# A change to a kernel

A Trainium2 kernel in Tile. Each change is traced through the code before it is run; then its result is given, and at the end why.

## The inputs

From the reference program:

~~~python
kernel_name = 'mk_seq_postln_d2_jaxref_r8_07a1cf'
~~~

The reference program's inputs, by name, type and shape:

~~~text
L0_attn_x: float32 [2, 1024, 128]
L0_attn_mask: bool [256, 256]
L0_attn_Wq: float32 [128, 128]
L0_attn_Wk: float32 [128, 128]
L0_attn_Wv: float32 [128, 128]
L0_attn_Wout: float32 [128, 128]
L0_ffn_wqkv: float32 [2, 128, 1536]
L0_ffn_q_scale: float32 [2, 64]
L0_ffn_k_scale: float32 [2, 64]
L0_ffn_wo: float32 [2, 512, 128]
L0_ffn_ln_g: float32 [2, 128]
L0_ffn_ln_b: float32 [2, 128]
L0_ffn_w1: float32 [2, 128, 682]
L0_ffn_b1: float32 [2, 682]
L0_ffn_w2: float32 [2, 341, 128]
L0_ffn_b2: float32 [2, 128]
L1_attn_Wq: float32 [2, 128, 128]
L1_attn_Wk: float32 [128, 128]
L1_attn_Wv: float32 [128, 128]
L1_attn_Wo: float32 [128, 256]
L1_ffn_gate_w: float32 [128, 8]
L1_ffn_fc_w: float32 [8, 128, 512]
L1_ffn_proj_w: float32 [8, 512, 128]
~~~

## The kernel

This version passes the check below. Parts that the changes do not touch are left out, as marked.

~~~python
from contextlib import ExitStack
import concourse.bass as bass
import concourse.tile as tile
from concourse import mybir
from concourse._compat import with_exitstack
F32 = mybir.dt.float32
AF = mybir.ActivationFunctionType
ALU = mybir.AluOpType
AX = mybir.AxisListType
P = 128
B = 2
T = 1024
D = 128
# ... lines 14 to 23 left out
E = 8
REGION = 32
ROWS = B * T
GROUPS = 4
SOON = 3
PARTS = (9, 8, 22)
TILES = sum(PARTS)
W = D + 16
C_ALL = C_DUMP + TILES
@with_exitstack
def transformer_kernel(ctx: ExitStack, tc: tile.TileContext, a, out):
# ... lines 35 to 42 left out
    for b, hf in blocks:
        x[b, hf] = xp.tile([P, NT, D], F32, tag=f"x{b}{hf}", name=f"x0_{b}{hf}")
    for hf in range(NBLK):
# ... lines 46 to 49 left out
    for n, w in enumerate(("Wq", "Wk", "Wv", "Wout")):
        nc.scalar.dma_start(wa[:, n, :], a[w])
    for hf in range(NBLK):
# ... lines 53 to 70 left out
        st = sp.tile([P, n, 6], F32, tag="ln_st", name="ln_st")
# ... lines 72 to 88 left out
    AHEAD = 7
    def first_attention(pool, pool2, psm, loads):
# ... lines 91 to 131 left out
        def spread(u):
# ... lines 133 to 141 left out
            for hf, q in enumerate((qa, qb)):
# ... lines 143 to 157 left out
        def max_score(m, h, j):
# ... lines 159 to 161 left out
            qt, kh, head = h // 4, h // 2 % 2, h % 2 + 2 * j
            s = ring("s_max")
            nc.tensor.matmul(
                s, q[32 * head : 32 * head + 32, qt * P : (qt + 1) * P],
                k[32 * head : 32 * head + 32, kh * 512 : (kh + 1) * 512],
# ... lines 167 to 169 left out
            return lambda: nc.vector.reduce_max(mx[:, head, qt, kh : kh + 1], s, axis=AX.X)
        def max_row(m):
            nm = pool2.tile([P, 16], F32, tag="nm", name=f"nm{m}")
            nc.vector.tensor_reduce(
                nm, mxs.pop(m).rearrange("p h t k -> p (h t) k"), AX.X, ALU.max, negate=True
            )
            nms[m] = nm
        def max_shift(m):
            ps = ring("ps_nm")
            nc.tensor.transpose(ps[:16, :P], nms.pop(m), ident)
# ... lines 180 to 185 left out
        def exp_score(m, h, j):
            q, k = qs[m], kts[m // 2 % 3]
            kt, head = h // 2, (h + AHEAD + 1) % 2 + 2 * j
# ... lines 189 to 191 left out
            nc.tensor.matmul(
                s, k[32 * head : 32 * head + 32, kt * P : (kt + 1) * P],
                q[32 * head : 32 * head + 32, :], start=True, stop=True,
            )
            pr = prs[m, kt]
            return lambda: nc.scalar.activation(pr[:, head, :], s, AF.Exp)
        def values(m, kt):
# ... lines 199 to 201 left out
            pr = prs.pop((m, kt))
# ... lines 203 to 207 left out
            if kt == 7:
                avs[m] = pool2.tile([P, 512], F32, tag="av", name="av")
                nc.scalar.copy(avs[m], accs.pop(m))
        def divide(m):
            b, g = divmod(m // 2, 4)
            qh = m % 2
            av = avs.pop(m)
# ... lines 215 to 251 left out
        def at(step, f, *args):
            also.setdefault(step, []).append((f, args))
        prepares = [(prepare_x, 0), (prepare_x, 1)]
        prepares += [(project, hf, n) for n in range(2) for hf in range(2)]
        for u in range(1, UNITS // 2):
            at(32 * u - 12, spread, u)
        for i, (f, *args) in enumerate(prepares):
            at(16 * 8 - 28 + 2 * i, f, 1, *args)
        for hf in range(2):
            at(16 * 8 + 4 + 2 * hf, prepare_values, 1, hf)
        for m in range(UNITS):
            at(16 * m + 16, max_row, m)
            at(16 * m + 17, max_shift, m)
            at(LATE + 16 * m + 21, divide, m)
            if m % 8 == 7:
                for hf in range(2):
                    at(LATE + 16 * m + 23 + hf, finish_z, m // 8, hf)
                    at(LATE + 16 * m + 25 + hf, finish_out, m // 8, hf)
        for i, load in enumerate(loads):
            at(24 + 2 * i, load)
# ... lines 272 to 274 left out
        for hf in range(2):
# ... lines 276 to 287 left out
        while i < len(stream) or due or also:
            t = stream[i][0] if i < len(stream) else 10 ** 6
            for group in (4, 3):
                part = stream[i : i + group]
                i += len(part)
                for consume in [f(*args) for _, f, *args in part]:
                    consume()
            t = stream[i][0] if i < len(stream) else 10 ** 6
            while due and due[0][0] <= t:
                _, m, kt = due.pop(0)
# ... lines 298 to 300 left out
            last = due[0][0] if due else 10 ** 6
            for step in sorted(also):
                if step <= min(t, last):
                    for f, args in also.pop(step):
                        f(*args)
    HID = 341
    CH = [(0, 128), (128, 128), (256, 85)]
    def load_local(pool, layer, dma):
# ... lines 309 to 312 left out
        ):
            stays = layer == 1 and name not in ("wqkv", "wo", "sc")
            w[name] = (wl if stays else pool).tile(shape, F32, tag=f"{name}{layer}", name=f"{name}_{layer}")
        dma(w["wqkv"], a["wqkv"][layer])
        for n, s in enumerate(("q_scale", "k_scale")):
            row = a[s][layer : layer + 1, :]
            dma(w["sc"][:, 0, n, :], row.to_broadcast([P, 64]))
            dma(w["sc"][:, 1, n, 0:32], row[:, 32:64].to_broadcast([P, 32]))
            dma(w["sc"][:, 1, n, 32:64], row[:, 0:32].to_broadcast([P, 32]))
        dma(w["wo"], a["wo"][layer].rearrange("(c p) d -> p c d", p=P))
        dma(w["w1"], a["w1"][layer])
        for c, (c0, m) in enumerate(CH):
            dma(w["w2"][:m, c, :], a["w2"][layer, c0 : c0 + m, :])
            for n in range(2):
                dma(
                    w["b1"][:m, n, c : c + 1],
                    a["b1"][layer, n * HID + c0 : n * HID + c0 + m].unsqueeze(1),
                )
        dma(w["b2"], a["b2"][layer : layer + 1, :].to_broadcast([P, D]))
# ... lines 332 to 338 stand in the diff
            sh = single("ps_sh")[:, :256].rearrange("p (t d) -> p t d", d=64)
            nc.tensor.matmul(sh, shift, x1[:, :, 64:128], start=True, stop=False)
            nc.tensor.matmul(sh[:, 1:4, :], carry, x1[:, 0:3, 64:128], start=False, stop=(hf == 0))
            if hf:
                nc.tensor.matmul(
                    sh[:, 0, :], carry, lasts[layer, b], start=False, stop=True
                )
# ... lines 346 to 351 stand in the diff
            ffs[layer, b, hf] = {"h": h, "ln": norm_factors(h, NT)}
        def ff_norm(layer, b, hf):
            f = ffs[layer, b, hf]
            norm_apply(f["h"], f["h"], f["ln"], NT)
        def ff_turn(layer, b, hf):
# ... lines 357 to 363 stand in the diff
            f["hnT"], f["xb2"], f["mts"] = hnT, xb2, []
        def ff_in(layer, b, hf, c):
            f, w = ffs[layer, b, hf], ws[layer]
            c0, m = CH[c]
            ps = double("ps_w1")
            for n in range(2):
                nc.tensor.matmul(
# ... lines 371 to 379 stand in the diff
            f["mts"].append(mt)
        def ff_out(layer, b, hf):
            f, w = ffs[layer, b, hf], ws[layer]
            ps = single("ps_w2")
            for i in range(NT):
                for c, (c0, m) in enumerate(CH):
                    nc.tensor.matmul(
                        ps[:, i * P : (i + 1) * P], f["mts"][c][:m, i * P : (i + 1) * P],
                        w["w2"][:m, c, :], start=(c == 0), stop=(c == 2),
                    )
            f["ps"] = ps
        def ff_add(layer, b, hf):
            f = ffs.pop((layer, b, hf))
# ... lines 393 to 399 stand in the diff
        factors = norm_factors(y, NT)
        def normed():
            xn = xp.tile([P, NT, D], F32, tag=f"x{b}{hf}", name=f"x2_{b}{hf}")
            norm_apply(xn, y, factors, NT)
            x[b, hf] = xn
        return normed
    def local_layers(pool, pool2, psl, ws, tab):
        def double(name):
            return psl.tile([P, 1024], F32, tag="d", bufs=3, name=name)
        def single(name):
            return psl.tile([P, 512], F32, tag="s", bufs=2, name=name)
        x_in = dict(x)
        tabls = []
        for layer in range(2):
            tabl = tab if layer else pool.tile([P, 8, 2, 2, 64], F32, name="tabl0")
            nc.gpsimd.tensor_mul(
                tabl.rearrange("p t a b d -> p t (a b d)"),
                tab.rearrange("p t a b d -> p t (a b d)"),
                ws[layer]["sc"].rearrange("p a b d -> p (a b d)").unsqueeze(1).to_broadcast([P, 8, 256]),
# ... lines 419 to 425 left out
            vbufs.append(v)
        for n in range(VB):
            vhbufs.append(pool.tile([P, 8, 65], F32, name=f"vh{n}"))
        N = 32
        tiles = [(layer, b, t) for layer in range(2) for t in range(8) for b in range(B)]
        hTs, x1s, lasts, st = {}, {}, {}, [{} for _ in range(N)]
        def head(layer, b, hf):
            xb = x[b, hf]
            hT = pool2.tile([P, 513], F32, tag="hT", name="hT", bufs=4)
            ps = single("ps_hT")
            transpose_tiles(ps, lambda i: xb[:, i, :], NT)
            nc.scalar.copy(hT[0:64, 0:512], ps[0:64, :])
            nc.vector.tensor_copy(hT[64:128, 1:513], ps[64:128, :])
            if hf == 0:
                nc.gpsimd.memset(hT[64:128, 0:1], 0.0)
            else:
# ... lines 442 to 448 stand in the diff
            normed = last_sum(x_in, b, hf)
            normed()
        def project(n):
            layer, b, t = tiles[n]
            s, w = st[n], ws[layer]
            s["hT"] = hTs[layer, b, t // NT][:, t % NT * P : (t % NT + 1) * P]
            ps = double("ps_qk2")
            for k in (1, 0):
                nc.tensor.matmul(
                    ps[:, k * 512 : (k + 1) * 512], s["hT"], w["wqkv"][:, k * 512 : (k + 1) * 512],
                    start=True, stop=True,
                )
            s["raw"] = pool2.tile([P, 1024], F32, tag="raw", name="raw", bufs=2)
            for k in (1, 0):
                nc.scalar.copy(s["raw"][:, k * 512 : (k + 1) * 512], ps[:, k * 512 : (k + 1) * 512])
        def rotate(n):
# ... lines 465 to 480 left out
        def squares(n):
            nc.scalar.activation(st[n]["sq"], st[n].pop("raw"), AF.Square)
        def project_v(n):
            layer, b, t = tiles[n]
            s = st[n]
            ps = single("ps_v2")
            nc.tensor.matmul(ps, s["hT"], ws[layer]["wqkv"][:, 1024:1536], start=True, stop=True)
            s["v"], s["vh"] = vbufs[n % VB], vhbufs[n % VB]
            s["v_ps"] = ps
        def keep_v(n):
            layer, b, t = tiles[n]
            s = st[n]
            nc.scalar.copy(s["v"][:, :, 0:64], s.pop("v_ps").rearrange("p (h d) -> p h d", d=64))
# ... lines 494 to 498 left out
        def factors(n):
            s = st[n]
            rn = s["rn"] = pool2.tile([P, 16], F32, tag="rn", name="rn", bufs=5)
            nc.vector.reduce_sum(rn, s.pop("sq").rearrange("p (h d) -> p h d", d=64), axis=AX.X)
            nc.gpsimd.tensor_scalar_max(rn, rn, 1e-24)
            nc.gpsimd.tensor_tensor(rn, rn, neghalf.to_broadcast([P, 16]), ALU.pow)
        def rotate_sum(n):
            s = st[n]
            rot = s["rot"] = s["t1"].rearrange("p n h d -> p (n h d)")
            nc.vector.tensor_add(rot, rot, s.pop("t2").rearrange("p n h d -> p (n h d)"))
# ... lines 509 to 512 left out
        def transpose_qk(n):
            layer, b, t = tiles[n]
            s = st[n]
            ps = double("ps_rot")
# ... lines 517 to 528 left out
        def scores(n):
            layer, b, t = tiles[n]
            s = st[n]
            ps = double("ps_sim")
# ... lines 533 to 554 left out
        def exps(n, ks):
            s = st[n]
            for k in ks:
                head = 2 * (k % 4) + k // 4
                nc.scalar.activation(
                    s["pm"][:, k, :], s["pm"][:, k, :], AF.Exp,
                    scale=s["rn"][:, head : head + 1], bias=s["nb"][:, k : k + 1],
                )
        def transpose_p(n):
            s = st[n]
            ps = double("ps_pT")
# ... lines 566 to 568 left out
        def outputs(n):
            s = st[n]
            ps = s["po"] = double("ps_o")
# ... lines 572 to 580 left out
        def divide(n):
            s = st[n]
            po = s.pop("po").rearrange("p (r x) -> p r x", r=2)[:, :, :260].rearrange(
# ... lines 584 to 592 left out
        def transpose_o(n):
            s = st[n]
            ps = single("ps_oT")
# ... lines 596 to 598 left out
        def add_out(n):
            layer, b, t = tiles[n]
            s = st[n]
            ps = single("ps_wo")
            for c in range(4):
                nc.tensor.matmul(
                    ps[:, :D], s["oT"][:, c, :], ws[layer]["wo"][:, c, :], start=(c == 0), stop=(c == 3)
                )
            s["wo_ps"] = ps
        def add_x(n):
            layer, b, t = tiles[n]
            nc.vector.tensor_add(
                x1s[layer, b, t // NT][:, t % NT, :], st[n].pop("wo_ps")[:, :D],
                x_at[layer, b, t // NT][:, t % NT, :],
            )
        x_at = {(0, b, hf): x[b, hf] for b in range(B) for hf in range(NBLK)}
        early, turns, late = {}, {}, {}
        def at(when, step, f, *args):
            when.setdefault(step, []).append((f, args))
        def do(when, step):
            for f, args in when.pop(step, ()):
                f(*args)
        def next_head(layer, b, hf):
            x_at[layer, b, hf] = x[b, hf]
            head(layer, b, hf)
        for layer in range(2):
            for hf in range(2 - layer):
                for b in range(B):
# ... lines 627 to 636 stand in the diff
                        at(turns, last + 10, next_head, 1, b, hf)
                    else:
                        at(early, last + 10, last_norm, b, hf)
        for hf in range(NBLK):
            for b in range(B):
                head(0, b, hf)
        def run(f, n, *args):
            if 0 <= n < N:
                f(n, *args)
        for step in range(N + 6):
            run(keys_before, step - 2)
            run(factors, step - 1)
            run(rotate_sum, step - 1)
            run(scale_k, step - 1)
            run(add_x, step - 6)
            do(early, step)
            run(transpose_qk, step - 2)
            run(transpose_p, step - 4)
            do(turns, step)
# ... lines 656 to 667 left out
            do(late, step)
        assert not early and not turns and not late
        return x_in, x1s, lasts
    def second_attention(pool, pool2, poolf, single, double, route, wc, woc, cs, ws, left):
        N = 16
        tiles = [(b, t) for t in range(8) for b in range(B)]
        kTs = {b: pool.tile([P, T], F32, name=f"kTc{b}") for b in range(B)}
        vs = {b: pool.tile([P, 8, D], F32, name=f"vc{b}") for b in range(B)}
        xTs, ys, st = {}, {}, [{} for _ in range(N)]
        def head(b, hf):
            ps = single("ps_xTc")
# ... lines 679 to 682 left out
        def project(n):
            b, t = tiles[n]
            hf, i = divmod(t, NT)
            ps = st[n]["ps"] = single("ps_qkv")
# ... lines 687 to 689 left out
        def rotate(n):
            b, t = tiles[n]
            s = st[n]
            ps = s.pop("ps")
# ... lines 694 to 696 left out
            for k, o in enumerate((t1, t2)):
# ... lines 698 to 705 left out
        def transpose_qk(n):
            b, t = tiles[n]
            s = st[n]
            ps = single("ps_rotc")
# ... lines 710 to 715 left out
        def scores(n):
# ... lines 717 to 720 left out
            for k in range(2):
                ps = double("ps_sc")
# ... lines 723 to 728 left out
        def exps(n):
# ... lines 730 to 735 left out
            for k, ps in enumerate(s.pop("sc")):
                nc.vector.tensor_add(ps[:, n_k - P : n_k], ps[:, n_k - P : n_k], causal)
                nc.vector.tensor_reduce(nmx[:, k : k + 1], ps[:, :n_k], AX.X, ALU.max, negate=True)
                nc.scalar.activation(
                    s["pc"][:, k, :n_k], ps[:, :n_k], AF.Exp,
                    bias=nmx[:, k : k + 1], accum_out=s["sums"][:, k : k + 1],
                )
        def transpose_p(n):
# ... lines 744 to 746 left out
            for k0 in range(0, t + 1, 2):
                k1 = min(k0 + 2, t + 1)
                ps = single("ps_pTc")
# ... lines 750 to 757 left out
        def outputs(n):
            b, t = tiles[n]
            s = st[n]
            ot = single("ps_oc")
# ... lines 762 to 768 left out
        def add_out(n):
# ... lines 770 to 772 left out
            ps = single("ps_woc")
            for k in range(2):
                nc.tensor.matmul(
                    ps[:, k * P : (k + 1) * P], s["oT"][:, k, :], woc[:, k, :], start=True, stop=True
                )
            nc.vector.reciprocal(s["sums"], s["sums"])
            y = ys[b, hf][:, i, :]
            nc.vector.scalar_tensor_tensor(
                y, ps[:, :P], s["sums"][:, 0:1], x[b, hf][:, i, :], ALU.mult, ALU.add
            )
            nc.vector.scalar_tensor_tensor(
                y, ps[:, P:256], s["sums"][:, 1:2], y, ALU.mult, ALU.add
            )
        def run(f, n, *args):
            if 0 <= n < N:
                f(n, *args)
        def pair(f, p, *args):
            if 0 <= p < N // 2:
                f(p, *args)
        def group(f, g, *args):
# ... lines 793 to 802 stand in the diff
            for f, args in when.pop(step, ()):
                f(*args)
# ... lines 805 to 822 stand in the diff
            p, odd = divmod(step - 6, 2)
            end = step >= N + 2
            run(project, step)
            run(transpose_p, step - 3)
            run(rotate, step)
            run(transpose_qk, step - 1)
            do(early, step)
            if odd:
                pair(route.norm, p)
            if not odd and p % 2 == 0 and not end:
                group(route.ranks, p // 2 - 1)
# ... lines 834 to 862 stand in the diff
            for step in range(FF_STEPS, N + 5):
                one(step, run_experts)
# ... lines 865 to 871 stand in the diff
            self.pool, self.pool2, self.single, self.gate, self.xs = pool, pool2, single, gate, xs
            self.base = pool.tile([P, E], F32, name="base")
            nc.vector.tensor_copy(self.base, cst[:, C_REG : C_REG + E])
            self.tabs = {}
            self.used = pool.tile([P, E + 1], F32, name="used")
            nc.vector.memset(self.used[:, :E], 0.0)
# ... lines 878 to 894 stand in the diff
            st6 = sp.tile([P, B, 6], F32, tag="r_st", name="r_st")
            mv = s["mv"] = sp.tile([P, B, 2], F32, tag="r_mv", name="r_mv")
            rs = s["rs"] = sp.tile([P, B], F32, tag="r_rs", name="r_rs")
            for b in range(B):
                nc.vector.bn_stats(st6[:, b, :], ys[b])
            for b in range(B):
                nc.vector.bn_aggr(mv[:, b, :], st6[:, b, :])
            nc.gpsimd.tensor_scalar_add(rs, mv[:, :, 1], EPS)
            nc.gpsimd.tensor_tensor(rs, rs, neghalf.to_broadcast([P, B]), ALU.pow)
        def norm(self, p):
            s = self.pairs[p]
            g, h = divmod(p, 2)
            s["xe"] = self.st[g]["xe"][:, 2 * h : 2 * h + 2]
            for b in range(B):
                nc.vector.tensor_scalar(
                    s["xe"][:, b, 0, :D], s["ys"][b], s["mv"][:, b, 0:1], s["rs"][:, b : b + 1],
                    ALU.subtract, ALU.mult,
                )
            nc.gpsimd.tensor_copy(s["xe"][:, :, 1, :D], s["xe"][:, :, 0, :D])
        def turn(self, p):
            s = self.pairs[p]
            ps = self.single("ps_xr")
            for b in range(B):
                nc.tensor.transpose(ps[:, b * P : (b + 1) * P], s["xe"][:, b, 0, :D], ident)
            s["xT"] = self.pool2.tile([P, B * P], F32, tag="xTr", name="xTr", bufs=2)
            nc.scalar.copy(s["xT"], ps[:, : B * P])
        def logits(self, p):
            s = self.pairs[p]
            g, h = divmod(p, 2)
            ps = self.single("ps_gate")
            for b in range(B):
                nc.tensor.matmul(
                    ps[:, b * E : (b + 1) * E], s["xT"][:, b * P : (b + 1) * P], self.gate,
                    start=True, stop=True,
                )
            if h == 0:
                self.st[g]["lg"] = self.pool2.tile([P, 4, E], F32, tag="g_lg", name="g_lg", bufs=2)
            nc.scalar.copy(
                self.st[g]["lg"][:, 2 * h : 2 * h + 2, :].rearrange("p b e -> p (b e)"), ps[:, : B * E]
            )
        def choose(self, g):
            s = self.st[g]
            rev = revidx.unsqueeze(1).to_broadcast([P, 4, E])
            def wide(v):
                return v.unsqueeze(2).to_broadcast([P, 4, E])
            rest = self.pool2.tile([P, 4, E], F32, tag="g_rest", name="g_rest", bufs=2)
            at = self.pool2.tile([P, 2, 4], F32, tag="g_at", name="g_at", bufs=2)
            ms = s["ms"] = self.pool2.tile([P, 2, 4], F32, tag="g_ms", name="g_ms", bufs=2)
            ohs = s["ohs"] = self.pool2.tile([P, 2, 4, E], F32, tag="g_ohs", name="g_ohs", bufs=2)
            v = s["lg"]
            for k in range(2):
                oh = ohs[:, k]
                nc.vector.reduce_max(ms[:, k], v, axis=AX.X)
                nc.vector.tensor_tensor(oh, v, wide(ms[:, k]), ALU.is_equal)
                nc.vector.tensor_mul(oh, oh, rev)
                nc.vector.reduce_max(at[:, k], oh, axis=AX.X)
                nc.vector.tensor_tensor(oh, oh, wide(at[:, k]), ALU.is_equal)
                if k == 0:
                    nc.vector.scalar_tensor_tensor(rest, oh, MASKED, v, ALU.mult, ALU.add)
                    v = rest
# ... lines 955 to 963 stand in the diff
            nc.tensor.matmul(ps[:, :40], cst[:, C_TRI : C_TRI + P], oh, start=True, stop=False)
            for n in range(1, 5):
                nc.tensor.matmul(
                    ps[:, 8 * n : 40], ones, oh[:, : 40 - 8 * n], start=False, stop=(n == 4)
                )
            s["rank"], s["count"] = ps[:, :32], ps[:, 32:40]
        def place(self, g):
            s = self.st[g]
            rk = self.pool2.tile([P, 4, E], F32, tag="g_rk", name="g_rk", bufs=2)
            nc.vector.tensor_add(
                rk, s["rank"].rearrange("p (b e) -> p b e", e=E),
                self.base.unsqueeze(1).to_broadcast([P, 4, E]),
            )
            nc.vector.tensor_add(self.base, self.base, s["count"])
            rows = self.pool2.tile([P, 2, 4, E], F32, tag="g_rows", name="g_rows", bufs=2)
            nc.vector.tensor_mul(rows, s["ohs"], rk.unsqueeze(1).to_broadcast([P, 2, 4, E]))
            row = s["row"] = self.pool2.tile([P, 2, 4], F32, tag="g_row", name="g_row", bufs=2)
            nc.vector.reduce_sum(row, rows, axis=AX.X)
            idx = s["idx"] = self.pool2.tile([P, 2, 4], mybir.dt.int32, tag="g_idx", name="g_idx", bufs=4)
            sm = self.pool2.tile([P, 4], F32, tag="g_sm", name="g_sm", bufs=2)
            nc.vector.tensor_add(sm, s["ex"][:, 0], s["ex"][:, 1])
            nc.vector.reciprocal(sm, sm)
            nc.vector.tensor_mul(
# ... lines 987 to 995 stand in the diff
                        out=self.xs,
                        out_offset=bass.IndirectOffsetOnAxis(ap=s["idx"][:, k, n : n + 1], axis=0),
                        in_=s["xe"][:, n, k, :], in_offset=None,
                    ))
                    for part in range(g - 1):
                        tc.declare_no_dep(i, group=f"part {part}", reason="other rows")
                    tc.add_to_no_dep_group(f"put {g}", i)
        def const(self, c, *n):
            v = cst[:, c : c + n[0] * (n[1] if len(n) > 1 else 1)]
            return v.rearrange("p (a b) -> p a b", a=n[0]) if len(n) > 1 else v
        def tile(self, shape, name):
            return self.pool.tile(shape, F32, name=name)
        def tiles_above(self, name, more):
            v = nc.vector
            n = self.tile([P, E], f"{name}_n")
            v.scalar_tensor_tensor(n, self.base, -float(more), self.const(C_REG, E), ALU.add, ALU.subtract)
# ... lines 1012 to 1018 left out
        def ends(self, name, n):
# ... lines 1020 to 1022 left out
            end = self.tile([P, E], f"{name}_end")
            v.reduce_sum(end, upto, axis=AX.X)
            return end
        def listed(self, name, number, end, step, start):
            v = nc.vector
            past = self.tile([P, number, E], f"{name}_past")
            v.tensor_tensor(
                past, end.unsqueeze(1).to_broadcast([P, number, E]),
# ... lines 1031 to 1039 left out
        def table(self, part):
            v = nc.vector
            last = part == len(PARTS) - 1
            name, number = f"t{part}", PARTS[part]
            used = self.used[:, :E]
            n = self.tiles_above(name, 0 if last else P - 1)
            v.tensor_sub(n, n, used)
            end = self.ends(name, n)
            step = self.tile([P, E], f"{name}_step")
            v.tensor_sub(step, self.used[:, 1:], used)
            v.scalar_tensor_tensor(step, step, float(REGION), n, ALU.add, ALU.subtract)
            self.tabs[part] = self.listed(name, number, end, step, self.used[:, 0:1])
            if not last:
                v.tensor_sub(end, n, end)
                v.tensor_scalar(end, end, float(number), 0.0, ALU.add, ALU.max)
                v.tensor_tensor(end, end, n, ALU.min)
                v.tensor_add(used, used, end)
    def apart(group, inst):
        i = inst.ins
        tc.declare_no_dep(i, group=group, reason="disjoint rows")
        tc.add_to_no_dep_group(group, i)
        return i
    def experts(pool2, pool3, single, double, route, ew, xs, yr):
        xst = xs.rearrange("(n p) c -> n p c", p=P)
        ewt = ew.rearrange("(e p) c -> e p c", p=P)
        st = [{} for _ in range(TILES)]
        BUFS = 8
        def load(j):
            s = st[j]
            s["x"] = pool2.tile([P, W], F32, tag="xj", name="xj", bufs=BUFS)
            s["w"] = pool2.tile([P, 1024], F32, tag="wj", name="wj", bufs=BUFS)
            part = 0 if j < PARTS[0] else 1 if j < PARTS[0] + PARTS[1] else 2
            n = j - sum(PARTS[:part])
            tab = route.tabs[part][0:1, n : n + 1]
            at = nc.values_load(
                tab, engines=[mybir.EngineType.SP], min_val=0, max_val=E * REGION - 1,
                skip_runtime_bounds_check_because="the table is bounded when it is written",
            )
            e = at >> (REGION.bit_length() - 1)
            e.max_val = E - 1
            nc.sync.dma_start(s["w"], ewt[bass.ds(e, 1)].rearrange("o p c -> (o p) c"))
            i = nc.sync.dma_start(s["x"], xst[bass.ds(at, 1)].rearrange("o p c -> (o p) c")).ins
            for g in range(part + 2, GROUPS):
                tc.declare_no_dep(i, group=f"put {g}", reason="full without it")
            tc.add_to_no_dep_group(f"part {part}", i)
        def turn(j):
            s = st[j]
            ps = single("ps_xj")
            nc.tensor.transpose(ps[:, :P], s["x"][:, :D], ident)
            s["xT"] = pool2.tile([P, P], F32, tag="xTj", name="xTj", bufs=4)
            nc.vector.tensor_copy(s["xT"], ps[:, :P])
            no = s["no"] = sp.tile([P, 1], F32, tag="no", name="no", bufs=6)
            nc.vector.tensor_scalar(
                no, s["x"][:, D + 1 : D + 2], 0.0, cst[:, C_DUMP + j : C_DUMP + j + 1],
                ALU.is_equal, ALU.mult,
            )
            nc.vector.tensor_add(no, no, s["x"][:, D + 1 : D + 2])
            s["own"] = pool2.tile([P, D], F32, tag="own", name="own", bufs=4)
            nc.scalar.activation(s["own"], s["x"][:, :D], AF.Identity, scale=s["x"][:, D + 2 : D + 3])
        def up(j):
            s = st[j]
            ps = double("ps_fc")
# ... lines 1102 to 1108 left out
        def down(j):
            s = st[j]
            ps = single("ps_out")
            for f in range(4):
                nc.tensor.matmul(
                    ps[:, :D], s["g"][:, f * P : (f + 1) * P], s["w"][:, 512 + f * P : 512 + (f + 1) * P],
                    start=(f == 0), stop=(f == 3),
                )
            y = pool2.tile([P, D], F32, tag="yj", name="yj", bufs=6)
            nc.vector.scalar_tensor_tensor(
                y, ps[:, :D], s["x"][:, D : D + 1], s["own"], ALU.mult, ALU.add
            )
            to = sp.tile([P, 1], mybir.dt.int32, tag="to", name="to", bufs=6)
            nc.gpsimd.tensor_copy(to, s["no"])
            apart("out", nc.gpsimd.indirect_dma_start(
                out=yr, out_offset=bass.IndirectOffsetOnAxis(ap=to, axis=0), in_=y, in_offset=None,
            ))
        def begin(n):
# ... lines 1127 to 1157 stand in the diff
            for b in range(B):
                both = pool3.tile([P, 2, T], F32, tag="pc", name="part", bufs=2)
                for hf in range(NBLK):
                    for k, queue in enumerate((nc.sync, nc.scalar)):
                        part = parts[b, hf, k] = both[:, hf, k * 512 : k * 512 + 512].rearrange(
                            "p (t d) -> p t d", d=D
                        )
                        r0 = 1 + k * ROWS + b * T + hf * 512
                        queue.dma_start(part, yr[r0 : r0 + 512].rearrange("(t p) d -> p t d", p=P))
            facts = {}
            def end(b, hf):
                y = parts[b, hf, 0]
                mv, rs = facts[b, hf]
                shift = sp.tile([P, NT], F32, tag="shift", name="shift")
                nc.vector.scalar_tensor_tensor(shift, mv[:, :, 0], -1.0, rs, ALU.mult, ALU.mult)
                for i in range(NT):
                    nc.scalar.activation(
                        y[:, i, :], y[:, i, :], AF.Identity, bias=shift[:, i : i + 1], scale=rs[:, i : i + 1]
                    )
                nc.sync.dma_start(
                    out[b, hf * 512 : (hf + 1) * 512].rearrange("(t p) d -> p t d", p=P), y
                )
            order = [(b, hf) for b in range(B) for hf in range(NBLK)]
            for n, (b, hf) in enumerate(order):
                y = parts[b, hf, 0]
                nc.vector.tensor_add(y, y, parts[b, hf, 1])
                facts[b, hf] = norm_factors(y, NT)
                if n:
                    end(*order[n - 1])
            end(*order[-1])
# ... lines 1188 to 1194 left out
    ws = [load_local(wlp, 0, later)]
# ... lines 1196 to 1205 left out
    ws.append(load_local(wlp, 1, later))
    dr = ctx.enter_context(tc.tile_pool(name="dr", bufs=1, space=bass.MemoryType.DRAM))
    xs = dr.tile([E * REGION * P, W], F32, name="xs")
    yr = dr.tile([1 + 2 * ROWS + TILES * P, D], F32, name="yr")
# ... lines 1210 to 1212 left out
    zero = cp.tile([P, W], F32, name="zero")
    nc.vector.memset(zero, 0.0)
    xz = xs.rearrange("(e n p) c -> e p n c", e=E, p=P)
    for e in range(E):
        later_too(xz[e, :, :16, :], zero.unsqueeze(1).to_broadcast([P, 16, W]))
# ... lines 1218 to 1224 left out
    with (
        tc.tile_pool(name="a1", bufs=1) as p1, tc.tile_pool(name="a2", bufs=2) as p2,
# ... lines 1227 to 1230 left out
    with (
        tc.tile_pool(name="l1", bufs=1) as p1, tc.tile_pool(name="l2", bufs=1) as p2,
        tc.tile_pool(name="psl", bufs=1, space=bass.MemoryType.PSUM) as psl,
        tc.manual_schedule(engines=ordered | {mybir.EngineType.Pool}),
    ):
        left = local_layers(p1, p2, psl, ws, tab)
    wlocal.__exit__(None, None, None)
    with (
        tc.tile_pool(name="c1", bufs=1) as p1, tc.tile_pool(name="c2", bufs=1) as p2,
        tc.tile_pool(name="psc", bufs=1, space=bass.MemoryType.PSUM) as psc,
        tc.manual_schedule(engines=ordered | {mybir.EngineType.Pool, mybir.EngineType.SP}),
    ):
        def double(name):
            return psc.tile([P, 1024], F32, tag="d", bufs=2, name=name)
        def single(name):
            return psc.tile([P, 512], F32, tag="s", bufs=4, name=name)
        route = Route(p1, p2, single, gate, xs)
        with tc.tile_pool(name="cf", bufs=1) as pf:
            rest = second_attention(p1, p2, pf, single, double, route, wc, woc, cs, ws, left)
        with tc.tile_pool(name="ce", bufs=1) as pe:
            run_experts = experts(pe, p2, single, double, route, ew, xs, yr)
            rest(run_experts)
            run_experts(None)
def _constants():
# ... lines 1255 to 1280 left out
    cst[:, C_DUMP : C_DUMP + TILES] = 1 + 2 * ROWS + np.arange(TILES)[None] * P + i[:, None]
# ... lines 1282 to 1288 left out
    for n, s in enumerate((scale * f(8.0), f(1.0) / scale)):
# ... lines 1290 to 1327 left out
~~~

## The check

Each version is built for the chip and then run in the instruction-level simulator with its race detector on. The run must end, and the outputs must be finite and agree with the reference within bounds. A version can fail by a data race, a semaphore race, a deadlock, NaN or inf, wrong values, a read of memory that it has not written, or a refusal by the build. The simulator fills memory that was never written with NaN and refuses most reads of bytes that still belong to an earlier tile. Tile gives a tile its slot at its first write; tiles of one tag take their slots in the order in which the code first writes them, while other ready work may be reordered; a deadlock over slots is found when the kernel is built. The race detector takes semaphore waits and drains, with what follows from them, as order. Queue order serves between TensorE's matmuls and transposes, except in the row-tile case below; on another engine it does not order a compute instruction's write after an earlier compute instruction's read, whatever the distance. It also counts as data races, when nothing orders them, two engines on one PSUM bank and 32-partition quadrant, reads included; two matmuls from different row tiles of one tiling mode into one bank and quadrant; and two Pool instructions in which different Q7 cores both read or both write the same 16 partitions, the cores being counted from each operand's start partition. A wait on an engine's compute instruction covers its earlier compute instructions. Most reads of SBUF or PSUM bytes last written under another tensor's name are refused, padding included.

## Change 1, to the kernel above

~~~diff
--- before.py
+++ after.py
@@ -332,7 +332,7 @@
         dma(w["lng"], a["ln_g"][layer].unsqueeze(1))
         dma(w["lnb"], a["ln_b"][layer].unsqueeze(1))
         return w
-    def feed_forward(pool2, single, double, ws, x1s, lasts):
+    def feed_forward(pool2, single, double, ws, x1s, lasts, mbufs=1, gbufs=2):
         ffs = {}
         def ff_shift(layer, b, hf):
             x1 = x1s[layer, b, hf]
@@ -346,6 +346,9 @@
             else:
                 lasts[layer, b] = xp.tile([P, 64], F32, tag="last", name="last", bufs=2)
                 nc.gpsimd.tensor_copy(lasts[layer, b], x1[:, 3, 64:128])
+            ffs[layer, b, hf] = {"sh": sh}
+        def ff_stats(layer, b, hf):
+            x1, sh = x1s[layer, b, hf], ffs[layer, b, hf]["sh"]
             h = pool2.tile([P, NT, D], F32, tag="h", name="h", bufs=2)
             nc.gpsimd.tensor_copy(h[:, :, 0:64], x1[:, :, 0:64])
             nc.vector.tensor_copy(h[:, :, 64:128], sh)
@@ -357,7 +360,7 @@
             f, w = ffs[layer, b, hf], ws[layer]
             ps = single("ps_hn")
             transpose_tiles(ps, lambda i: f["h"][:, i, :], NT)
-            hnT = pool2.tile([P, 512], F32, tag="hnT", name="hnT")
+            hnT = pool2.tile([P, 512], F32, tag="hnT", name="hnT", bufs=mbufs)
             nc.scalar.activation(hnT, ps, AF.Identity, scale=w["lng"], bias=w["lnb"])
             xb2 = pool2.tile([P, NT, D], F32, tag="xb2", name="xb2", bufs=2)
             nc.gpsimd.tensor_add(xb2, x1s[layer, b, hf], w["b2"].unsqueeze(1).to_broadcast([P, NT, D]))
@@ -371,9 +374,15 @@
                     ps[:m, n * 512 : (n + 1) * 512],
                     w["w1"][:, n * HID + c0 : n * HID + c0 + m], f["hnT"], start=True, stop=True,
                 )
-            gl = pool2.tile([P, 512], F32, tag="gl", name="gl", bufs=2)
+            gl = pool2.tile([P, 512], F32, tag="gl", name="gl", bufs=gbufs)
             nc.scalar.activation(gl[:m], ps[:m, 512:], AF.Gelu, bias=w["b1"][:m, 1, c : c + 1])
-            mt = pool2.tile([P, 512], F32, tag=f"mt{c}", name=f"mt{c}", bufs=1)
+            f["parts"] = f.get("parts", {})
+            f["parts"][c] = ps, gl
+        def ff_gate(layer, b, hf, c):
+            f, w = ffs[layer, b, hf], ws[layer]
+            m = CH[c][1]
+            ps, gl = f["parts"].pop(c)
+            mt = pool2.tile([P, 512], F32, tag=f"mt{c}", name=f"mt{c}", bufs=mbufs)
             nc.vector.scalar_tensor_tensor(
                 mt[:m], ps[:m, :512], w["b1"][:m, 0, c : c + 1], gl[:m], ALU.add, ALU.mult
             )
@@ -393,7 +402,7 @@
             x2 = xp.tile([P, NT, D], F32, tag=f"x{b}{hf}", name=f"xf_{b}{hf}")
             nc.vector.tensor_add(x2, f["ps"].rearrange("p (t d) -> p t d", d=D), f["xb2"])
             x[b, hf] = x2
-        return ff_shift, ff_norm, ff_turn, ff_in, ff_out, ff_add
+        return ff_shift, ff_stats, ff_norm, ff_turn, ff_in, ff_gate, ff_out, ff_add
     def last_sum(x_in, b, hf):
         y = xp.tile([P, NT, D], F32, tag="y", bufs=2, name=f"yl{b}{hf}")
         nc.gpsimd.tensor_add(y, x[b, hf], x_in[b, hf])
@@ -442,7 +451,7 @@
                 nc.gpsimd.tensor_copy(hT[64:128, 0:1], hTs[layer, b, 0][64:128, 512:513])
             hTs[layer, b, hf] = hT
             x1s[layer, b, hf] = xp.tile([P, NT, D], F32, tag=f"x{b}{hf}", name=f"xl_{b}{hf}")
-        ff_shift, ff_norm, ff_turn, ff_in, ff_out, ff_add = feed_forward(
+        ff_shift, ff_stats, ff_norm, ff_turn, ff_in, ff_gate, ff_out, ff_add = feed_forward(
             pool2, single, double, ws, x1s, lasts
         )
         def last_norm(b, hf):
@@ -627,10 +636,12 @@
                     last = 16 * layer + 8 * hf + 6 + b
                     block = (layer, b, hf)
                     at(late, last + 6, ff_shift, *block)
+                    at(late, last + 6, ff_stats, *block)
                     at(early, last + 7, ff_norm, *block)
                     at(late, last + 7, ff_turn, *block)
                     for c in range(3):
                         at(late, last + 8, ff_in, *block, c)
+                        at(late, last + 8, ff_gate, *block, c)
                     at(late, last + 9, ff_out, *block)
                     at(early, last + 10, ff_add, *block)
                     if layer == 0:
@@ -793,10 +804,10 @@
             if 0 <= g < SOON:
                 f(g, *args)
         x_in, x1s, lasts = left
-        ff_shift, ff_norm, ff_turn, ff_in, ff_out, ff_add = feed_forward(
-            poolf, single, double, ws, x1s, lasts
+        ff_shift, ff_stats, ff_norm, ff_turn, ff_in, ff_gate, ff_out, ff_add = feed_forward(
+            poolf, single, double, ws, x1s, lasts, mbufs=2, gbufs=4
         )
-        early, middle, late, normed = {}, {}, {}, {}
+        early, late, normed = {}, {}, {}
         def at(when, step, f, *args):
             when.setdefault(step, []).append((f, args))
         def do(when, step):
@@ -805,18 +816,20 @@
         def sum_up(b):
             normed[b] = last_sum(x_in, b, 1)
         for b in range(B):
-            block, first = (1, b, 1), 2 * b
+            block = (1, b, 1)
             at(late, b, ff_shift, *block)
+            at(late, b, ff_stats, *block)
             at(early, b + 1, ff_norm, *block)
             at(late, b + 1, ff_turn, *block)
-            at(late, first + 2, ff_in, *block, 0)
-            at(late, first + 2, ff_in, *block, 1)
-            at(middle, first + 3, ff_in, *block, 2)
-            at(late, first + 3, ff_out, *block)
-            at(early, first + 4, ff_add, *block)
-            at(early, first + 4, sum_up, b)
-            at(early, first + 5, lambda b=b: normed[b]())
-            at(middle, first + 5, head, b, 1)
+            for c, step in enumerate(((2, 2, 3), (3, 4, 4))[b]):
+                at(late, step, ff_in, *block, c)
+                at(early, step + 1, ff_gate, *block, c)
+            at(late, b + 4, ff_out, *block)
+            at(early, b + 5, ff_add, *block)
+            at(late, b + 5, sum_up, b)
+            at(early, b + 6, lambda b=b: normed[b]())
+            at(late, b + 6, head, b, 1)
+        at(late, 1, route.lay_out)
         for b in range(B):
             head(b, 0)
         def one(step, run_experts):
@@ -834,29 +847,34 @@
                 group(route.place, p // 2 - 1)
                 if p // 2 == 2:
                     route.table(0)
-                group(route.scatter, p // 2 - 1, 0)
-            if odd and p % 2 == 0:
-                group(route.scatter, p // 2 - 1, 1)
+                for n in range(2):
+                    group(route.scatter, p // 2 - 1, n)
+            if odd and p % 2 == 0 and not end:
+                for n in range(2, 4):
+                    group(route.scatter, p // 2 - 1, n)
             if step == N:
                 run_experts(0)
-            do(middle, step)
             run(scores, step - 2)
             if odd and not end:
                 pair(route.turn, p)
             run(exps, step - 2)
             run(outputs, step - 4)
-            if end and not odd and p % 2 == 0:
-                group(route.ranks, p // 2 - 1)
-                group(route.place, p // 2 - 1)
-                group(route.scatter, p // 2 - 1, 0)
-            if end and odd:
-                pair(route.turn, p)
+            if step == N + 2:
+                group(route.ranks, SOON - 1)
+                group(route.place, SOON - 1)
+                group(route.scatter, SOON - 1, 0)
             run(add_out, step - 5)
-            if odd:
+            if odd and not end:
                 pair(route.logits, p)
-            else:
+            if not odd:
                 pair(lambda p: route.stats(p, [ys[b, p // NT][:, p % NT, :] for b in range(B)]), p)
-            if odd and p % 2:
+            if step == N + 2:
+                route.table(1)
+                group(route.scatter, SOON - 1, 1)
+            if step == N + 3:
+                group(route.scatter, SOON - 1, 2)
+                run_experts(1)
+            if odd and p % 2 and not end:
                 group(route.choose, p // 2)
             do(late, step)
         def rest(run_experts):
@@ -865,7 +883,7 @@
         FF_STEPS = 8
         for step in range(FF_STEPS):
             one(step, None)
-        assert not early and not middle and not late
+        assert not early and not late
         return rest
     class Route:
         def __init__(self, pool, pool2, single, gate, xs):
@@ -878,17 +896,18 @@
             nc.vector.memset(self.used[:, E:], 1000.0)
             self.pairs = [{} for _ in range(2 * GROUPS)]
             self.st = [{} for _ in range(GROUPS)]
+            self.oh = [pool.tile([P, 5, E], F32, name=f"oh{n}") for n in range(2)]
+            for oh in self.oh:
+                nc.gpsimd.memset(oh[:, 4, :], 0.0)
+        def lay_out(self):
             for g in range(GROUPS):
-                xe = self.st[g]["xe"] = pool.tile([P, 4, 2, W], F32, name=f"xe{g}")
+                xe = self.st[g]["xe"] = self.pool.tile([P, 4, 2, W], F32, name=f"xe{g}")
                 for k in range(2):
                     nc.gpsimd.memset(xe[:, :, k, D + 2 :], 1.0 - k)
                 nc.gpsimd.tensor_copy(
                     xe[:, :, :, D + 1].rearrange("p n k -> p k n"),
                     cst[:, C_DEST : C_DEST + 32].rearrange("p (k n) -> p k n", k=2)[:, :, 4 * g : 4 * g + 4],
                 )
-            self.oh = [pool.tile([P, 5, E], F32, name=f"oh{n}") for n in range(2)]
-            for oh in self.oh:
-                nc.gpsimd.memset(oh[:, 4, :], 0.0)
         def stats(self, p, ys):
             s = self.pairs[p]
             s["ys"] = ys
@@ -955,9 +974,9 @@
             nc.vector.tensor_add(self.oh[g % 2][:, :4, :], ohs[:, 0], ohs[:, 1])
             ex = s["ex"] = self.pool2.tile([P, 2, 4], F32, tag="g_ex", name="g_ex", bufs=2)
             nc.vector.tensor_sub(ex, ms, ms[:, 0:1].to_broadcast([P, 2, 4]))
-            nc.scalar.activation(ex, ex, AF.Exp)
         def ranks(self, g):
             s = self.st[g]
+            nc.scalar.activation(s["ex"], s["ex"], AF.Exp)
             ps = self.single("ps_rank")
             oh = self.oh[g % 2].rearrange("p n e -> p (n e)")
             ones = cst[:, C_ONES : C_ONES + P]
@@ -987,9 +1006,9 @@
                 s["xe"][:, :, :, D].rearrange("p b k -> p k b"), s["ex"],
                 sm.unsqueeze(1).to_broadcast([P, 2, 4]),
             )
-        def scatter(self, g, h):
+        def scatter(self, g, n):
             s = self.st[g]
-            for n in (2 * h, 2 * h + 1):
+            for _ in range(1):
                 for k in range(2):
                     nc.gpsimd.tensor_copy(s["idx"][:, k, n : n + 1], s["row"][:, k, n : n + 1])
                     i = apart("put", nc.gpsimd.indirect_dma_start(
@@ -1127,31 +1146,36 @@
             for j in range(n, n + BUFS):
                 load(j)
         def run_all(n):
-            if n is not None:
+            if n == 0:
                 begin(n)
-                return
-            for k in range(TILES + 1):
-                between(k)
-                for f, j in ((up, k), (turn, k + 2), (down, k - 1), (load, k - 1 + BUFS)):
-                    if 0 <= j < TILES and (f is not load or k):
-                        f(j)
-            finish()
-        def between(k):
-            if k == 0:
-                route.norm(7)
-                route.table(1)
+            elif n == 1:
                 turn(0)
                 turn(1)
+            else:
+                for k in range(TILES + 1):
+                    for f, j in ((up, k), (turn, k + 2), (down, k - 1), (load, k - 1 + BUFS)):
+                        if 0 <= j < TILES and (f is not load or k):
+                            f(j)
+                    between(k)
+                finish()
+        def between(k):
+            last = GROUPS - 1
+            if k == 0:
+                route.scatter(last - 1, 3)
+                route.turn(6)
+                route.norm(7)
+            if k == 1:
+                route.logits(6)
                 route.turn(7)
-            if k == 1:
+            if k == 2:
                 route.logits(7)
-                route.choose(GROUPS - 1)
-            if k == 3:
-                route.ranks(GROUPS - 1)
-                route.place(GROUPS - 1)
-                route.scatter(GROUPS - 1, 0)
-            if k == 5:
-                route.scatter(GROUPS - 1, 1)
+                route.choose(last)
+            if k == 4:
+                route.ranks(last)
+                route.place(last)
+            if 4 <= k < 8:
+                route.scatter(last, k - 4)
+            if k == 6:
                 route.table(2)
         def finish():
             parts = {}
~~~

### Trace

1. The diff, in order.
- `feed_forward` gains `mbufs=1, gbufs=2`. `ff_shift` is cut after the `lasts` copy, and `ff_stats` takes over the `h` copies.
- `hnT` takes `mbufs`, `gl` takes `gbufs`, `mt{c}` takes `mbufs`. `ff_in` keeps `ps, gl` in `f["parts"][c]`; the new `ff_gate` does the DVE gate.
- `local_layers` calls the two new halves directly after their first halves.
- `second_attention` drops `middle`, uses `mbufs=2, gbufs=4`, and has new steps for the feed-forward, `sum_up` and `head`. `lay_out` goes to late 1.
- `one` makes scatter one column `n` at a time. Group 2's ranks, place, scatters and `table(1)` go to steps 18 and 19. Turn and logits of pair 6 leave step 19, and `run_experts(1)` enters it.
- `Route`: `xe` set-up moves to `lay_out`; Exp on `ex` moves from `choose` to `ranks`.
- `run_all` gains n == 1; `between` runs after the step's work, with a new spread.

2. Local layers. For each block, late `last + 6` runs `ff_shift` then `ff_stats`; nothing of another block comes between, because their two `at` calls stand next to each other. `ffs[...] = {"sh": sh}` exists before `ff_stats` reads it. Late `last + 8` runs in, gate, in, gate, in, gate, so `gl` and `ps` live as before and the defaults keep bufs at 1 and 2. `f["mts"].append(mt)` is now in `ff_gate`, in order c = 0, 1, 2, which `ff_out` indexes. The instruction stream there is the old one.

3. Can the `double` slots deadlock in the second attention? There are two slots of 2 banks. `ff_in` holds one from late s to early s+1.
- b0: c0 and c1 in late 2, c2 in late 3. b1: c0 in late 3, c1 and c2 in late 4. That is exactly 2 per step.
- Gates: early 3 (two), early 4 (b0 c2, b1 c0), early 5 (two).
- In `one`, `do(early, step)` stands before `run(scores, step - 2)`, which takes two `double`s and frees them in `exps` before `do(late, step)`.

So at step 3 the PE scores wait for DVE gates, which wait for the Gelus of step 2. No cycle forms.

4. The `single` slots: four. `ps_w2` of b0 is taken in late 4 and freed in early 5. Between them come `project(5)`, `transpose_p(2)` (tile t=1, one pass of `range(0, 2, 2)`) and `transpose_qk(4)`: three singles in the printed lines. With `ps_w2` that is four, so nothing waits on a later `ff_add`. For b1 the steps are late 5 to early 6, with `project(6)`, `transpose_p(3)` (t=1, one) and `transpose_qk(5)`: again three. Lines 710 to 715 are left out, but the one visible `single` there is the tile.

5. Orders inside the feed-forward. Late 2 holds `ff_in` b0 c0, c1, then `ff_turn` b1; `hnT` of b0 is still needed in late 3, and 2 bufs hold both. `ff_norm` b1 is early 2. `ff_out` b0 (late 4) follows the gates of early 3 and 4; `ff_out` b1 (late 5) follows those of early 4 and 5. At most two `gl` are live, of 4. `ff_add` early b+5, `sum_up` late b+5, `normed` early b+6, `head` late b+6: each reads what the one before set. `project(8)` is the first to use hf=1 and runs at step 8; the heads run at steps 6 and 7. All keys are at most 7, so the shortened assertion holds after FF_STEPS = 8.

6. Tag "y" has 2 bufs: `yl01` lives from late 5 to early 6, `yl11` from late 6 to early 7. One at a time. Statistic tiles from `norm_factors` also live one at a time here: late 0 to early 1, late 1 to early 2, then those two.

7. Space. cf grows by 12 KiB to h 4 + hnT 4 + xb2 4 + gl 8 + mt 12 = 32 KiB. The later pool ce, opened after cf closes, holds wj alone at 8 × 4 KiB = 32 KiB plus xj 4.5 KiB and more. The larger of the two is still ce, so the peak does not move.

8. Is `xe` written before it is read? `lay_out` at late 1 fills columns D+1 and D+2 on, for all four groups. `norm(0)` at step 7 is the first use of `self.st[g]["xe"]`; column D comes from `place`. Every byte of `xe[:, n, k, :]` has a writer before `scatter`.

9. Route timetable by hand, with step = 6 + 2p + odd.
- `norm(p)`: 7 to 19 for p = 0..6; p = 7 in `between(0)`. `stats(7)` at step 20 precedes it.
- `turn` and `logits`: p = 0..5 at steps 7..17; p = 6 turn at k=0 and logits k=1; p = 7 turn k=1 and logits k=2.
- `choose`: groups 0, 1, 2 at steps 9, 13, 17; group 3 at k=2 after `logits(7)`.
- `ranks`/`place`: steps 10, 14, then 18 by `step == N + 2`; the first block skips 18 through `not end`. Group 3 at k=4.
- Scatter: group 0 at 10 and 11, group 1 at 14 and 15, group 2 n=0, 1 at 18, n=2 at 19, n=3 at k=0; group 3 at k=4..7.

Each (g, n) occurs once. Exp on `ex` now falls in `ranks`, still before `place` reads `s["ex"]`.

10. Could an expert load miss a row? Table 0 is made at step 14, after place(1); loads 0 to 7 at step 16 drop only `put 2` and `put 3`, while groups 0 and 1 are all emitted by step 15. Load 8 (k=1) is also part 0. Table 1 is at step 18 after place(2). Load 9, the first of part 1, is at k = 2, as k - 1 + 8 = 9; scatter(2, 3) is emitted in `between(0)`, so its dependency on `put 2` stands. Part 2 starts at load 17, k = 10; the last scatter is k = 7 and table 2 is k = 6, after place(3).

Are the dropped orders true? After two groups 2048 rows, or 16 tiles, over 8 experts leave at least 9 full tiles, PARTS[0]; after three, 24 tiles leave at least 17 = 9 + 8. Full tiles get no more rows, so a later put writes other rows.

11. `run_experts(1)` at step 19 does turn(0) and turn(1), whose loads were emitted at 16. The loop's `turn, k + 2` starts at 2, so none is missed or doubled. `own` has 4 bufs: turn(k+2) needs the slot of k-2, released by down(k-2) one trip earlier. `xj`: load(k+7) follows down(k-1) in the same trip. No slot waits on a later instruction.

12. Ring tiles of Route. `g_row` (2 bufs): row(3) at k=4 takes row(1)'s slot, last read at step 15; row(2) is read at k=0 from the other. `g_idx` has 4. `xTr` has 2: pairs 6 and 7 fit. `oh[1]` rewritten at k=2 was last read by ranks(1). `ps_rank` is freed by `place` right after.

13. Engine rules: the moved instructions keep their operands. GpSimd touches no PSUM in `lay_out` or `sum_up`; the Trainium skill says it cannot. Gelu and the gate read different banks of `ps`.

14. Weighing: no fault is found. The riskiest new access is scatter(2, 3), moved beyond the attention into `between(0)`; it is closed by `for g in range(part + 2, GROUPS)`, which keeps part 1's dependency on `put 2`, and load 9 is emitted two trips later. The next is the `double` pair held across a step, closed by the place of `do(early, step)` before `scores`. Left-out lines on slot counts remain a small risk. The forecast is a pass.

Verdict before the run: it passes the check (chance of passing: 85 in 100).

### Result

The version passed the check. It also gave the right result on a Trainium2 chip.

## Why change 1 passed

A near version deadlocked:

~~~text
DeadlockException: Deadlock detected!
Tile hnT_8974 (needed by I-8975, InstActivation from kernel.py::364) is waiting for a slot of tag 'hnT' (without tag= or offset=, a tile's tag is its name) of pool 'cf' (bufs=1); all of that tag's slots are held by hnT_8885.
Tile ps_w1_9017 (needed by I-9018, InstMatmult from kernel.py::373) is waiting for a slot of tag 'd' of pool 'psc' (bufs=2); all of that tag's slots are held by ps_sc_9004, ps_sc_9006.
If the tiles on a line above must be live at the same time, raise bufs= for their tag or give some of them another tag.
  line 1348, in kernel: with tile.TileContext(nc) as tc:
~~~

From that version to this one:

~~~diff
--- before.py
+++ after.py
@@ -361,5 +361,5 @@
             ps = single("ps_hn")
             transpose_tiles(ps, lambda i: f["h"][:, i, :], NT)
-            hnT = pool2.tile([P, 512], F32, tag="hnT", name="hnT")
+            hnT = pool2.tile([P, 512], F32, tag="hnT", name="hnT", bufs=mbufs)
             nc.scalar.activation(hnT, ps, AF.Identity, scale=w["lng"], bias=w["lnb"])
             xb2 = pool2.tile([P, NT, D], F32, tag="xb2", name="xb2", bufs=2)
~~~

The tightest place is tag `hnT` in pool `cf`. Late step 2 runs `ff_in` of block 0 for c = 0 and 1, then `ff_turn` of block 1, which first writes its `hnT`. Block 0's c = 2 comes only in late step 3, from `((2, 2, 3), (3, 4, 4))[b]`, and still reads block 0's `hnT`. Both must live at once. `bufs=mbufs`, with `mbufs=2` passed by `second_attention`, gives them two slots.

The near version lacks only that argument, so the tag has one slot. Its message names the activation that waits for `hnT`, held by an earlier `hnT`, and a `ps_w1` that waits for tag 'd', held by two `ps_sc` tiles. Likely chain, as the message does not print it: the scalar engine stops at block 1's `hnT` activation. The `AF.Exp` calls that release `ps_sc` come after it in the code. Block 0's last `ps_w1` matmul needs a 'd' slot and must run before the first `hnT` is released. The cycle closes.

The rule comes from the message: tiles that must be live at the same time need enough `bufs` for their tag, or another tag for some of them. The order of uses comes from the code.

The trace in hindsight. The forecast was right. Step 5 decided it: "`hnT` of b0 is still needed in late 3, and 2 bufs hold both", though it did not follow the cycle that one slot would cause. Step 3 counted the 'd' slots that complete that cycle.

Step 1 is false where it says "Group 2's ranks, place, scatters and `table(1)` go to steps 18 and 19": the fourth scatter stands in `between(0)`, as step 9 gives. Step 14 ranks scatter(2, 3) as riskiest and omits `hnT`; the near run shows `hnT` as a proven weak point.

Steps 4 and 6 rest partly on left-out lines, for slots in `transpose_qk` and other uses of tag "y". The pass settles those doubts for the simulator, and the chip gave the right result.

To carry over. When a change splits one block's uses of a tile across steps and starts the next block in between, count the tiles of that tag live at once against `bufs`. Then, where `manual_schedule` fixes the engine's order, follow the stalled engine's later instructions to the other slots they would release.
